# A change to a kernel

A Trainium2 kernel in raw Bass. Each change is traced through the code before it is run; then its result is given, and at the end why.

## The inputs

The reference program's inputs, by name, type and shape:

~~~text
L0_attn_x: float32 [8, 512, 128]
L0_attn_Wq: float32 [128, 1024]
L0_attn_Wk: float32 [128, 1024]
L0_attn_Wv: float32 [128, 1024]
L0_attn_pre_proj: float32 [16, 16]
L0_attn_post_proj: float32 [16, 16]
L0_attn_mem_k: float32 [16, 16, 64]
L0_attn_mem_v: float32 [16, 16, 64]
L0_attn_Wo: float32 [1024, 128]
L0_attn_bo: float32 [128]
L0_ffn_W1: float32 [8, 128, 256]
L0_ffn_b1: float32 [8, 256]
L0_ffn_W3: float32 [8, 128, 256]
L0_ffn_b3: float32 [8, 256]
L0_ffn_W2: float32 [8, 256, 128]
L0_ffn_b2: float32 [8, 128]
L0_ffn_Wg: float32 [128, 8]
L0_ffn_bg: float32 [8]
L0_ffn_Wf: float32 [128, 128]
L0_ffn_bf: float32 [128]
L1_attn_norm_w: float32 [128]
L1_attn_norm_b: float32 [128]
L1_attn_qkv_w: float32 [384, 128]
L1_attn_qkv_b: float32 [384]
L1_attn_proj_w: float32 [128, 128]
L1_attn_proj_b: float32 [128]
L1_ffn_Wr: float32 [128, 8]
L1_ffn_W1: float32 [8, 128, 512]
L1_ffn_b1: float32 [8, 512]
L1_ffn_W2: float32 [8, 512, 128]
L1_ffn_b2: float32 [8, 128]
~~~

## The kernel

This version passes the check below. Parts that the changes do not touch are left out, as marked.

~~~python
from contextlib import ExitStack
import numpy as np
import concourse.bass as bass
from concourse import mybir
F32 = mybir.dt.float32
BF16 = mybir.dt.bfloat16
ALU = mybir.AluOpType
ACT = mybir.ActivationFunctionType
AX = mybir.AxisListType
P = 128
B, T, C = 8, 512, 128
NT = T // P
H, DH, NM = 16, 64, 16
HC = H * DH // P
NIT = H // 2
E0, HID0 = 8, 256
E1, HID1 = 8, 512
HM1 = HID1 // P
CAP = int(T / E1 * 1.25)
EPS = 1e-5
MASKED = -3.3895313892515355e38
KEYS = NM + T
# ... lines 23 to 28 stand in the diff
        self.sem, self.per_row, self.preset = sem, per_row, preset
    def at(self, b, n):
        return b * self.per_row + (n + self.preset)
def build(nc, x, Wq, Wk, Wv, pre, post, mem_k, mem_v, Wo, bo, W1, b1, W3, b3, W2, b2, Wg, bg, Wf, bf,
          norm_w, norm_b, qkv_w, qkv_b, proj_w, proj_b, Wr, V1, c1, V2, c2, out):
    with ExitStack() as ctx:
# ... lines 35 to 41 left out
        tr = ps("tr", [P, 512])
        sa = ps("sa", [P, 512])
        mb = ps("mb", [P, 2, 512])
        x_next = sb("x_next", [P, NT, C])
# ... lines 46 to 53 left out
        b2f = sb("b2f", [E0 + 1, C])
        wg = sb("wg", [P, E0])
        bg_b = sb("bg_b", [P, E0])
# ... lines 57 to 60 left out
        c1c = sb("c1c", [P, E1, HM1])
        c2_b = sb("c2_b", [CAP, E1, C])
        qkvT = sb("qkvT", [P, 3, C])
# ... lines 64 to 68 left out
        ident = sb("ident", [P, P])
        ident_h = sb("ident_h", [P, P], BF16)
        causal = sb("causal", [P, P], BF16)
        before = sb("before", [P, P], BF16)
        ones_h = sb("ones_h", [P, P], BF16)
        slot_no = sb("slot_no", [P, CAP])
        ties0 = sb("ties0", [P, E0, E0])
# ... lines 76 to 84 left out
        one_hot = arena[:, 0:2560].rearrange("p (t e s) -> p t e s", t=NT, e=E1)
        weighted = arena[:, 2560:5120].rearrange("p (t e s) -> p t e s", t=NT, e=E1)
        backT = arena[0:CAP, 5120:9216].rearrange("p (e t) -> p e t", e=E1)
        y_slots = arena[0:CAP, 9216:10240].rearrange("p (e c) -> p e c", e=E1)
        xb = sb("xb", [P, NT, C])
# ... lines 90 to 93 left out
        xn = sb("xn", [P, NT, C])
        xnT = sb("xnT", [P, T])
        gates = sb("gates", [P, NT, E0 + 1])
        gatesT = sb("gatesT", [E0 + 1, T])
        lg = sb("lg", [P, NT, E0])
        pr = sb("pr", [P, NT, E0])
# ... lines 100 to 103 left out
        facc = sb("facc", [P, NT, C])
        mt_slot = sb("mt_slot", [P, 2, C])
        w13 = sb("w13", [P, 2, HID0])
        gv = sb("gv", [P, 2, KEYS])
# ... lines 108 to 110 left out
        den = sb("den", [P, 2])
# ... lines 112 to 122 left out
        x1 = sb("x1", [P, NT, C])
        sg = hh[:, 0, :].rearrange("p (t c) -> p t c", t=NT)
        hn = xb
        hT = attnT[:, 0, :]
        qk = attn[:, :, :].rearrange("p a (t k c) -> p (a t) k c", t=2, k=2)
        vT = hu[:, 1, :]
        cw = sb("cw", [P, C])
        cwT = sb("cwT", [P, C])
        cmax = sb("cmax", [P, 1])
        csum = sb("csum", [P, 1])
        aT = attnT[:, 1, :]
        s1 = sb("s1", [P, NT, C])
        chosen = sb("chosen", [P, NT, E1], BF16)
        pos = sb("pos", [P, NT, E1])
        bufT = kept[:, :, :].rearrange("p a n -> p (a n)")[:, 0:E1 * CAP].rearrange("p (e s) -> p e s", e=E1)
        hid = ex[:, :, :].rearrange("p a n -> p (a n)")[:, 0:2 * HM1 * CAP].rearrange("p (a m s) -> p a m s", a=2, m=HM1)
        y_out = sb("y_out", [P, NT, C])
# ... lines 140 to 145 left out
        x_loaded = Signal(sem("x_loaded"), 16)
        x_taken = Signal(sem("x_taken"), 1)
        def sig(name, per_row, preset=0):
            return Signal(sem(name), per_row, preset)
# ... lines 150 to 152 left out
        key0_ps = sig("key0_ps", 1)
        key0_ready = sig("key0_ready", 1)
        misc_ready = sig("misc_ready", NIT * MISC)
        misc_free = [sig(f"misc_free{i}", NIT * MISC // 2, 1) for i in range(2)]
        sc_ready = sig("sc_ready", NIT * UNITS)
# ... lines 158 to 168 left out
        mem_kept = sig("mem_kept", NIT * UNITS, 2)
# ... lines 170 to 172 left out
        xnT_ps = sig("xnT_ps", 3)
        xnT_ready = sig("xnT_ready", 3)
# ... lines 175 to 179 left out
        gatesT_ready = sig("gatesT_ready", 1)
        facc_ps = sig("facc_ps", 1)
        facc_ready = sig("facc_ready", 1)
# ... lines 183 to 190 stand in the diff
        v_ps = sig("v_ps", 1)
        vT_ready = sig("vT_ready", 1)
        cw_ps = sig("cw_ps", 1)
        cmax_ready = sig("cmax_ready", 1)
        cexp_done = sig("cexp_done", 1)
        cw_ready = sig("cw_ready", 1)
        cwT_ps = sig("cwT_ps", 1)
        cwT_ready = sig("cwT_ready", 1)
        aT_ps = sig("aT_ps", 1)
        aT_ready = sig("aT_ready", 1)
        proj_ps = sig("proj_ps", 1)
# ... lines 202 to 220 stand in the diff
            n = NM + P * (t + 1)
            at = 0 if n <= 512 else 512 - NM - 256
            flat = sc[:, 2 * (u % 2):2 * (u % 2) + 2, :].rearrange("p a n -> p (a n)")
            return flat[:, at:at + n], n
        def bank(i):
            return sc[:, i, :]
        def misc_done(b, it, name):
            return misc_ready.sem, misc_ready.at(b, it * MISC + MISCS.index(name) + 1)
        def misc_left(b, it, name):
            n = MISCS.index(name)
            return misc_free[n % 2].sem, misc_free[n % 2].at(b, it * (MISC // 2) + n // 2 + 1)
        N_A, N_B = 10, 23
        @block.sync
        def _(sp):
            sp.dma_start(wq_raw, Wq).then_inc(loaded_a, 16)
            sp.dma_start(wk_raw, Wk).then_inc(loaded_a, 16)
            sp.dma_start(wv_raw, Wv).then_inc(loaded_a, 16)
            sp.dma_start(wo_sb, Wo.rearrange("(c p) n -> p c n", p=P)).then_inc(loaded_a, 16)
# ... lines 239 to 243 left out
            sp.dma_start(kept[0:H, 0, 0:H], pre).then_inc(loaded_a, 16)
            sp.dma_start(kept[0:H, 1, 0:H], post).then_inc(loaded_a, 16)
            sp.dma_start(hh[:, 0, 0:C], Wf).then_inc(loaded_a, 16)
            sp.dma_start(x_next[:, :, :], x[0].rearrange("(t p) c -> p t c", p=P)).then_inc(x_loaded.sem, 16)
            n = 0
            def load(dst, src):
                nonlocal n
                sp.dma_start(dst, src).then_inc(loaded_b, 16)
# ... lines 252 to 276 left out
            sp.wait_ge(su_act, 6)
# ... lines 278 to 280 left out
            sp.dma_start(c1c[:, :, :], c1).then_inc(loaded_b, 16)
            sp.dma_start(c2_b[:, :, :].rearrange("p e c -> p (e c)"),
                         c2.rearrange("e c -> (e c)").rearrange("(a n) -> a n", a=1).partition_broadcast(CAP)
                         ).then_inc(loaded_b, 16)
            def store(b, row):
                sp.wait_ge(out_ready.sem, out_ready.at(b, 1))
                sp.dma_start(row.rearrange("(t p) c -> p t c", p=P), y_out[:, :, :]).then_inc(stored.sem, 16)
            with sp.Fori(0, B - 1) as b:
                sp.wait_ge(x_taken.sem, x_taken.at(b, 1))
# ... lines 290 to 295 stand in the diff
        @block.gpsimd
        def _(pool):
            pool.memset(ident[:, :], 0.0)
# ... lines 299 to 302 left out
            pool.memset(ties0[:, :, :], 1.0)
# ... lines 304 to 311 left out
            pool.drain()
            for m in (ident, ident_h):
                pool.affine_select(out=m[:, :], in_=m[:, :], compare_op=ALU.not_equal, fill=1.0,
                                   base=0, pattern=[[-1, P]], channel_multiplier=1)
            pool.affine_select(out=causal[:, :], in_=causal[:, :], compare_op=ALU.is_ge, fill=MASKED,
                               base=0, pattern=[[-1, P]], channel_multiplier=1)
            pool.affine_select(out=before[:, :], in_=before[:, :], compare_op=ALU.is_gt, fill=0.0,
                               base=0, pattern=[[1, P]], channel_multiplier=-1)
            pool.affine_select(out=ties0[:, :, :], in_=ties0[:, :, :], compare_op=ALU.is_gt, fill=0.0,
                               base=0, pattern=[[-1, E0], [1, E0]], channel_multiplier=0)
            pool.affine_select(out=ties1[:, :, :], in_=ties1[:, :, :], compare_op=ALU.is_gt, fill=0.0,
                               base=0, pattern=[[1, E1], [-1, E1]], channel_multiplier=0)
# ... lines 324 to 327 left out
            pool.drain()
# ... lines 329 to 332 left out
            for k in range(2):
                pool.tensor_copy(mt_slot[:, k, :], mt_all[:, 0, k, :]).then_inc(mt_ready[k].sem, 1)
            pool.tensor_copy(w13[:, :, :], w13_all[:, 0, :, :]).then_inc(w13_ready.sem, 4)
            pool.tensor_copy(gv[:, 0, 0:NM], g_all[:, 0, 0, :]).then_inc(g_ready[0].sem, 1)
# ... lines 337 to 344 stand in the diff
                    pool.wait_ge(tr_ready.sem, tr_ready.at(b, n - 2))
                    pool.nop(nofuse=True)
                    pool.tensor_scalar(attn[:, u % 2, 0:P * (t + 1)], kept[:, u % 2, NM:NM + P * (t + 1)],
                                       rden[:, u % 2:u % 2 + 1], 1.0, ALU.mult, ALU.mult
                                       ).then_inc(attn_ready.sem, 1)
                def next_m(it, k):
                    pool.nop(nofuse=True)
                    pool.tensor_copy(mt_slot[:, k:k + 1, :], mt_all[:, bass.ds(it + 1, 1), k, :]
                                     ).then_inc(mt_ready[k].sem, 1)
                def next_w13(it, side, m):
                    pool.wait_ge(*misc_done(b, it, ("h1_", "h3_")[side] + str(m)))
                    pool.nop(nofuse=True)
# ... lines 357 to 359 left out
                def step(it, first=False):
                    if first:
                        pool.wait_ge(key0_ps.sem, key0_ps.at(b, 1))
# ... lines 363 to 369 stand in the diff
                    pool.wait_ge(*misc_done(b, it, "keys1"))
                    next_m(it, 1)
# ... lines 372 to 376 left out
                    pool.tensor_copy(gv[:, 0:1, 0:NM], g_all[:, bass.ds(it + 1, 1), 0, :]).then_inc(g_ready[0].sem, 1)
# ... lines 378 to 383 left out
                step(0, first=True)
                with pool.Fori(1, NIT) as it:
# ... lines 386 to 395 stand in the diff
            def setup_copy(dst, src, pe_stage, scale=None):
                act.wait_ge(su_pe, pe_stage)
                ins = act.activation(dst, src, ACT.Copy, scale=1.0 if scale is None else scale)
# ... lines 399 to 401 left out
            for w, dst in ((0, wqT), (1, wkT), (2, wvT)):
                for half in range(2):
                    setup_copy(dst[:, 4 * half:4 * half + 4, :],
# ... lines 405 to 421 left out
            setup_copy(xnT[:, 0:E0], tr[:, 0:E0], stages.b2turned)
            setup_copy(b2f[0:E0, :], bank(2)[0:E0, 0:C], stages.b2folded)
            setup_copy(hT, bank(3), stages.qkvturned)
            assert step[0] == SU_ACT
            def evacuate(b, it, name, dst, bias=None):
                act.wait_ge(*misc_done(b, it, name))
                n = MISCS.index(name) % 2
                if bias is None:
                    ins = act.activation(dst, mb[:, n, :], ACT.Copy)
# ... lines 431 to 448 stand in the diff
                    evacuate(b, it, f"h1_{m}", h1[:, m, :], b1c[:, bass.ds(it, 1), m])
                def exps(it, u):
                    t, n = u % NT, it * UNITS + u + 1
                    src, w = score_slot(u, t)
                    act.wait_ge(nmax_ready.sem, nmax_ready.at(b, n))
                    act.activation(ex[:, u % 2, 0:w], src, ACT.Exp, bias=nmax[:, u % 2:u % 2 + 1]
                                   ).then_inc(exp_done.sem, 1)
                def values(it, k, first):
                    if not (first and k == 0):
                        act.wait_ge(av_done.sem, av_done.at(b, it * UNITS + (k - 1) * NT))
                    evacuate(b, it, f"values{k}", wv[:, :, k, :])
                def turned(it, u):
                    t, n = u % NT, it * UNITS + u + 1
                    act.wait_ge(rden_ready.sem, rden_ready.at(b, n))
                    act.activation(attn_mem[:, t, bass.ds(2 * it + u // NT, 1), :],
                                   kept[:, u % 2:u % 2 + 1, 0:NM], ACT.Copy, scale=rden[:, u % 2:u % 2 + 1]
                                   ).then_inc(mem_kept.sem, 1)
# ... lines 466 to 469 left out
                def tanhs(it, m):
                    act.wait_ge(*misc_left(b, it, f"h3_{m}"))
                    act.activation(ht[:, m, :], hu[:, m, :], ACT.Tanh, scale=0.5).then_inc(th_ready.sem, 1)
# ... lines 473 to 499 left out
                step(0, first=True)
                with act.Fori(1, NIT) as it:
# ... lines 502 to 512 stand in the diff
                act.activation(pr[:, :, :], lg[:, :, :], ACT.Exp).then_inc(gexp_done.sem, 1)
                act.wait_ge(xnT_ps.sem, xnT_ps.at(b, 3))
                act.activation(hT, bank(2), ACT.Copy).then_inc(xnT_ready.sem, 1)
                act.wait_ge(v_ps.sem, v_ps.at(b, 1))
                act.activation(vT, bank(3), ACT.Identity, bias=v_bias[:, 0:1]).then_inc(vT_ready.sem, 1)
                act.wait_ge(cmax_ready.sem, cmax_ready.at(b, 1))
                act.activation(cw[:, :], tr[:, 0:C], ACT.Exp, bias=cmax[:, 0:1], scale=float(1.0 / np.sqrt(T))
                               ).then_inc(cexp_done.sem, 1)
                act.wait_ge(cwT_ps.sem, cwT_ps.at(b, 1))
                act.activation(cwT[:, :], tr[:, 0:C], ACT.Copy).then_inc(cwT_ready.sem, 1)
                act.wait_ge(aT_ps.sem, aT_ps.at(b, 1))
                act.activation(aT, bank(2), ACT.Copy).then_inc(aT_ready.sem, 1)
                for half in range(2):
# ... lines 526 to 542 stand in the diff
            pre_col = ht[:, 1, 0:HC * H].rearrange("p (c h) -> p c h", c=HC)
            post_col = ht[:, 1, HC * H:2 * HC * H].rearrange("p (c h) -> p c h", c=HC)
# ... lines 545 to 571 left out
            dve.tensor_tensor(qk_bias[:, :, :].rearrange("p a c -> p (a c)"), bank(0)[:, 0:2 * C],
                              qk_bias[:, :, :].rearrange("p a c -> p (a c)"), ALU.add)
            dve.tensor_tensor(v_bias[:, :], bank(1)[:, 0:1], v_bias[:, :], ALU.add)
            dve.tensor_scalar(qkvT[:, :, :].rearrange("p a c -> p (a c)"), hT[:, 0:3 * C], cmax[:, 0:1], None, ALU.mult)
            dve.tensor_copy(projT[:, :], hT[:, 3 * C:4 * C])
            dve.tensor_copy(mt_all[:, NIT, :, :], mt_all[:, 0, :, :])
            dve.tensor_copy(g_all[:, NIT, :, :], g_all[:, 0, :, :])
            dve.drain()
            for s in (misc_free[0], misc_free[1], kept_ready, attn_ready, tr_ready, attnT_ready, av_done,
                      mem_kept, stored):
# ... lines 582 to 588 stand in the diff
                for t in range(NT):
# ... lines 590 to 595 stand in the diff
                                            ALU.subtract, ALU.mult)
                ins.then_inc(xn_ready.sem, 1)
            def softmax_top2(b, n, logits, bias, ties):
                dve.wait_ge(logit_ps.sem, logit_ps.at(b, n))
                if bias is None:
                    dve.tensor_copy(lg[:, :, :], logits)
                else:
                    dve.tensor_tensor(lg[:, :, :], logits, bias[:, :].unsqueeze(1).to_broadcast([P, NT, E0]), ALU.add)
                dve.drain()
                dve.tensor_reduce(red[:, :], lg[:, :, :], AX.X, ALU.max)
                dve.drain()
                dve.tensor_tensor(lg[:, :, :], lg[:, :, :], red[:, :].unsqueeze(2).to_broadcast([P, NT, E0]),
                                  ALU.subtract).then_inc(logit_ready.sem, 1)
                dve.wait_ge(gexp_done.sem, gexp_done.at(b, n))
                dve.tensor_reduce(red[:, :], pr[:, :, :], AX.X, ALU.add)
                dve.drain()
                dve.reciprocal(red[:, :], red[:, :])
                dve.drain()
                dve.tensor_tensor(pr[:, :, :], pr[:, :, :], red[:, :].unsqueeze(2).to_broadcast([P, NT, E0]), ALU.mult)
                dve.drain()
                other = pr[:, :, :].unsqueeze(2).to_broadcast([P, NT, E0, E0])
                own = pr[:, :, :].unsqueeze(3).to_broadcast([P, NT, E0, E0])
                dve.tensor_tensor(cmpa[:, :, :, :], other, own, ALU.is_gt)
                dve.tensor_tensor(cmpb[:, :, :, :], other, own, ALU.is_equal)
                dve.drain()
                dve.tensor_tensor(cmpb[:, :, :, :], cmpb[:, :, :, :],
                                  ties[:, :, :].unsqueeze(1).to_broadcast([P, NT, E0, E0]), ALU.mult)
                dve.drain()
                dve.tensor_tensor(cmpa[:, :, :, :], cmpa[:, :, :, :], cmpb[:, :, :, :], ALU.add)
                dve.drain()
                dve.tensor_reduce(rank[:, :, :], cmpa[:, :, :, :], AX.X, ALU.add)
# ... lines 627 to 650 stand in the diff
                    t, n = u % NT, it * UNITS + u + 1
                    src, w = score_slot(u, t)
                    dve.wait_ge(sc_ready.sem, sc_ready.at(b, n))
                    dve.nop(nofuse=True)
                    dve.max(top8[:, u % 2, :], src).then_inc(top_done.sem, 1)
                    dve.wait_ge(top_done.sem, top_done.at(b, n))
                    dve.tensor_scalar(nmax[:, u % 2:u % 2 + 1], top8[:, u % 2, 0:1], -1.0, None, ALU.mult
                                      ).then_inc(nmax_ready.sem, 1)
                def keep(it, u):
                    t, n = u % NT, it * UNITS + u + 1
                    src, w = score_slot(u, t)
                    dve.wait_ge(exp_done.sem, exp_done.at(b, n))
                    dve.wait_ge(attn_ready.sem, attn_ready.at(b, n - 2))
                    dve.wait_ge(mem_kept.sem, mem_kept.at(b, n - 2))
                    dve.scalar_tensor_tensor(out=kept[:, u % 2, 0:w], in0=src, scalar=top8[:, u % 2, 7:8],
                                             in1=ex[:, u % 2, 0:w], op0=ALU.is_ge, op1=ALU.mult,
                                             accum_out=den[:, u % 2:u % 2 + 1]).then_inc(kept_ready.sem, 1)
                    dve.wait_ge(kept_ready.sem, kept_ready.at(b, n))
                    dve.reciprocal(rden[:, u % 2:u % 2 + 1], den[:, u % 2:u % 2 + 1]).then_inc(rden_ready.sem, 1)
                def hidden3(it, m):
                    dve.wait_ge(*misc_done(b, it, f"h3_{m}"))
                    dve.wait_ge(*misc_left(b, it, f"h1_{m}"))
# ... lines 673 to 676 left out
                def silu(it, m):
                    dve.wait_ge(th_ready.sem, th_ready.at(b, it * 2 + m + 1))
                    dve.scalar_tensor_tensor(out=hh[:, m, :], in0=ht[:, m, :], scalar=1.0, in1=hu[:, m, :],
                                             op0=ALU.add, op1=ALU.mult).then_inc(hh_ready.sem, 1)
                def experts_out(it, half):
                    dve.wait_ge(*misc_done(b, it, f"out{half}"))
# ... lines 683 to 689 left out
                def step(it):
# ... lines 691 to 709 left out
                    experts_out(it, 0)
                    experts_out(it, 1)
# ... lines 712 to 726 stand in the diff
                dve.wait_ge(qk_ps.sem, qk_ps.at(b, 1))
                for j in range(2):
                    ins = dve.tensor_tensor(
                        qk[:, 2 * j:2 * j + 2, :, :].rearrange("p t a c -> p t (a c)"),
# ... lines 731 to 776 stand in the diff
            pe.wait_ge(consts, 1)
            pe.wait_ge(loaded_a, 16 * N_A)
# ... lines 779 to 854 left out
            for a in range(4):
                ins = pe.transpose(bank(3)[:, a * P:(a + 1) * P], qk[:, a, 0, :], ident[:, :])
            done(ins, stages.qkvturned)
            pe.wait_ge(su_act, SU_ACT)
            pe.matmul(bank(0)[:, 0:2 * C], csum[:, 0:1].to_broadcast([P, P]), hT[:, 0:2 * C], start=True, stop=True)
            done(pe.matmul(bank(1)[:, 0:1], hT[:, 2 * C:3 * C], csum[:, 0:1], start=True, stop=True), stages.biases)
            pe.wait_ge(su_dve, SU_DVE)
            def turn(dst_bank, src):
# ... lines 863 to 891 stand in the diff
                    for at, width, lhsT, rhs, start, stop in pieces:
                        ins = pe.matmul(mb[:, n % 2, at:at + width], lhsT, rhs, start=start, stop=stop)
                    ins.then_inc(misc_ready.sem, 1)
                def value_keys(it, k):
                    misc(it, ("keys0", "keys1")[k], [(0, T, mt_slot[:, k, :], xnT[:, :], True, True)])
                def values(it, k):
                    misc(it, f"values{k}", [(t * C, C, xnT[:, t * P:(t + 1) * P],
# ... lines 899 to 909 left out
                def scores(it, u):
                    t, n = u % NT, it * UNITS + u + 1
                    dst, w = score_slot(u, t)
# ... lines 913 to 920 left out
                    pe.matmul(dst[:, w - P:w], ident_h[:, :], causal[:, :], start=False, stop=True,
                              skip_group_check=True).then_inc(sc_ready.sem, 1)
                def turned(it, u):
# ... lines 924 to 926 left out
                    for j in range(t + 1):
                        ins = pe.transpose(tr[:, j * P:(j + 1) * P], attn[:, u % 2, j * P:(j + 1) * P], ident[:, :])
                    ins.then_inc(tr_ready.sem, 1)
                def attend(it, u):
                    t, n = u % NT, it * UNITS + u + 1
                    pe.wait_ge(attnT_ready.sem, attnT_ready.at(b, n))
                    for j in range(t + 1):
                        ins = pe.matmul(sa[:, t * C:(t + 1) * C], attnT[:, u % 2, j * P:(j + 1) * P],
                                        wv[:, j, u // NT % 2, :], start=False, stop=False, skip_group_check=True)
# ... lines 936 to 944 stand in the diff
                        turned(it, -2)
                    pe.wait_ge(mt_ready[1].sem, mt_ready[1].at(b, it))
                    value_keys(it, 1)
                    if not first:
# ... lines 949 to 951 left out
                    if not first:
# ... lines 953 to 964 left out
                    pe.wait_ge(*misc_left(b, it, "values0"))
                    attend(it, 0)
                    pe.wait_ge(g_ready[1].sem, g_ready[1].at(b, it + 1))
                    pe.wait_ge(*misc_left(b, it, "keys1"))
# ... lines 969 to 986 left out
                    pe.wait_ge(*misc_left(b, it, "values1"))
# ... lines 988 to 996 left out
                for g in range(2):
                    if g == 0:
                        pe.wait_ge(attnT_ready.sem, attnT_ready.at(b, NIT * UNITS))
# ... lines 1000 to 1010 left out
                turn(bank(0), xn).then_inc(xnT_ps.sem, 1)
                pe.wait_ge(xnT_ready.sem, xnT_ready.at(b, 2))
                for t in range(NT):
                    ins = pe.matmul(bank(1)[:, t * E1:(t + 1) * E1], xnT[:, t * P:(t + 1) * P], wr[:, :],
# ... lines 1015 to 1017 left out
                turn(bank(2), hn).then_inc(xnT_ps.sem, 1)
                pe.wait_ge(xnT_ready.sem, xnT_ready.at(b, 3))
                for t in range(NT):
# ... lines 1021 to 1049 stand in the diff
                                    start=True, stop=True)
                ins.then_inc(proj_ps.sem, 1)
                def expert_up(e):
# ... lines 1053 to 1059 stand in the diff
                    ins.then_inc(hid_ps.sem, 1)
                def back(e):
                    if e == 0:
                        pe.wait_ge(weighted_ready.sem, weighted_ready.at(b, 1))
                        pe.wait_ge(s1_ready.sem, s1_ready.at(b, 1))
                    if e >= 2:
                        pe.wait_ge(back_ready.sem, back_ready.at(b, e - 1))
                    for t in range(NT):
# ... lines 1068 to 1093 stand in the diff
    memr = 19
    b2turned, b2folded, qkvturned, biases = 28, 29, 30, 31
    act_memr = 23
    act_b2turned = 32
    def turned(self, w, half):
        return 2 * w + half + 1
# ... lines 1100 to 1133 left out
~~~

## The check

Each version is built for the chip and then run in the instruction-level simulator with its race detector on. The run must end, and the outputs must be finite and agree with the reference within bounds. A version can fail by a data race, a semaphore race, a deadlock, NaN or inf, wrong values, a read of memory that it has not written, or a refusal by the build. The simulator fills memory that was never written with NaN and refuses most reads of bytes that still belong to an earlier tile.

## Change 1, to the kernel above

~~~diff
--- before.py
+++ after.py
@@ -23,6 +23,8 @@
 UNITS = 2 * NT
 MISCS = ("keys1", "values0", "h1_0", "h3_0", "values1", "h1_1", "h3_1", "keys0", "out0", "out1")
 MISC = len(MISCS)
+START_AT = (1, 2, 3, 5, 6)
+PE_START_AT = (1, 2, 5, 6)
 assert E0 == NIT and C == P
 class Signal:
     def __init__(self, sem, per_row, preset=0):
@@ -183,8 +185,7 @@
         memT_ps = sig("memT_ps", 2)
         memT_ready = sig("memT_ready", 2)
         s0_ready = sig("s0_ready", 1)
-        z_ready = sig("z_ready", 1)
-        ez_ready = sig("ez_ready", 2)
+        gate_tanh = sig("gate_tanh", 3)
         x1_ready = sig("x1_ready", 1)
         qk_ps = sig("qk_ps", 1)
         qk_ready = sig("qk_ready", 1)
@@ -202,19 +203,18 @@
         s1_ready = sig("s1_ready", 1)
         chosen_ready = sig("chosen_ready", 1)
         pos_ps = sig("pos_ps", 1)
-        one_hot_ready = sig("one_hot_ready", 1)
+        one_hot_ready = sig("one_hot_ready", NT)
         weighted_ready = sig("weighted_ready", 1)
         buf_ps = sig("buf_ps", 2)
         buf_ready = sig("buf_ready", 2)
         back_ps = sig("back_ps", E1)
         back_ready = sig("back_ready", E1)
         hid_ps = sig("hid_ps", E1)
-        hid_act = sig("hid_act", E1)
-        hid_dve = sig("hid_dve", E1)
+        hid_ready = sig("hid_ready", E1)
         y_ps = sig("y_ps", 2)
         y_ready = sig("y_ready", 2)
-        comb_ps = sig("comb_ps", 1)
-        out_ready = sig("out_ready", 1)
+        comb_ps = sig("comb_ps", 2)
+        out_ready = sig("out_ready", 1, 1)
         stored = Signal(sem("stored"), 16, 16)
         block = ctx.enter_context(nc.Block())
         def score_slot(u, t):
@@ -290,6 +290,8 @@
                 sp.dma_start(x_next[:, :, :], x[bass.ds(b + 1, 1)].rearrange("o (t p) c -> p (o t) c", p=P)
                              ).then_inc(x_loaded.sem, 16)
                 store(b, out[bass.ds(b, 1)].rearrange("o t c -> (o t) c"))
+            sp.wait_ge(x_taken.sem, x_taken.at(B - 1, 1))
+            sp.dma_start(x_next[:, :, :], x[0].rearrange("(t p) c -> p t c", p=P)).then_inc(x_loaded.sem, 16)
             store(B - 1, out[B - 1])
             sp.wait_ge(stored.sem, stored.at(B - 1, 16))
         N_B += 2
@@ -337,8 +339,8 @@
             def root(b, n):
                 pool.wait_ge(var_ready.sem, var_ready.at(b, n))
                 pool.tensor_tensor(rstd[:, :], veps[:, :], neghalf[:, :], ALU.pow).then_inc(rstd_ready.sem, 1)
+            root(0, 1)
             with pool.Fori(0, B) as b:
-                root(b, 1)
                 def normalise(it, u):
                     t, n = u % NT, it * UNITS + u + 1
                     pool.wait_ge(rden_ready.sem, rden_ready.at(b, n))
@@ -363,7 +365,8 @@
                     else:
                         pool.wait_ge(*misc_done(b, it - 1, "keys0"))
                     next_m(it, 0)
-                    pool.wait_ge(sc_ready.sem, sc_ready.at(b, it * UNITS))
+                    if not first:
+                        pool.wait_ge(sc_ready.sem, sc_ready.at(b, it * UNITS))
                     pool.nop(nofuse=True)
                     pool.tensor_copy(gv[:, 1:2, 0:NM], g_all[:, bass.ds(it, 1), 1, :]).then_inc(g_ready[1].sem, 1)
                     normalise(it, 0)
@@ -386,10 +389,12 @@
                     step(it)
                 root(b, 2)
                 root(b, 3)
-                pool.wait_ge(one_hot_ready.sem, one_hot_ready.at(b, 1))
-                pool.tensor_tensor(weighted[:, :, :, :], one_hot[:, :, :, :],
-                                   pr[:, :, :].unsqueeze(3).to_broadcast([P, NT, E1, CAP]), ALU.mult
-                                   ).then_inc(weighted_ready.sem, 1)
+                for t in range(NT):
+                    pool.wait_ge(one_hot_ready.sem, one_hot_ready.at(b, t + 1))
+                    ins = pool.tensor_tensor(weighted[:, t, :, :], one_hot[:, t, :, :],
+                                             pr[:, t, :].unsqueeze(2).to_broadcast([P, E1, CAP]), ALU.mult)
+                ins.then_inc(weighted_ready.sem, 1)
+                root(b + 1, 1)
         @block.scalar
         def _(act):
             step = [0]
@@ -431,18 +436,26 @@
                 else:
                     ins = act.activation(dst, mb[:, n, :], ACT.Identity, bias=bias)
                 ins.then_inc(misc_free[n].sem, 1)
-            with act.Fori(0, B) as b:
+            def row_start(b):
                 act.wait_ge(xnT_ps.sem, xnT_ps.at(b, 1))
-                act.activation(xnT[:, :], bank(0), ACT.Copy).then_inc(xnT_ready.sem, 1)
+                act.activation(xnT[:, :], tr[:, :], ACT.Copy).then_inc(xnT_ready.sem, 1)
+                yield
                 act.wait_ge(key0_ps.sem, key0_ps.at(b, 1))
-                act.activation(gv[:, 0, NM:KEYS], mb[:, 0, :], ACT.Copy).then_inc(key0_ready.sem, 1)
+                act.activation(gv[:, 0, NM:KEYS], sa[:, :], ACT.Copy).then_inc(key0_ready.sem, 1)
+                yield
                 act.wait_ge(logit_ready.sem, logit_ready.at(b, 1))
                 act.activation(pr[:, :, :], lg[:, :, :], ACT.Exp).then_inc(gexp_done.sem, 1)
+                yield
                 act.wait_ge(gatesT_ps.sem, gatesT_ps.at(b, 1))
-                act.activation(gatesT[:, :], bank(2)[0:E0 + 1, :], ACT.Copy).then_inc(gatesT_ready.sem, 1)
+                act.activation(gatesT[:, :], tr[0:E0 + 1, :], ACT.Copy).then_inc(gatesT_ready.sem, 1)
+                yield
                 act.wait_ge(facc_ps.sem, facc_ps.at(b, 1))
-                act.activation(facc[:, :, :].rearrange("p t c -> p (t c)"), bank(3), ACT.Copy
+                act.activation(facc[:, :, :].rearrange("p t c -> p (t c)"), tr[:, :], ACT.Copy
                                ).then_inc(facc_ready.sem, 1)
+                yield
+            for _part in row_start(0):
+                pass
+            with act.Fori(0, B) as b:
                 def value_keys(it, k):
                     evacuate(b, it, ("keys0", "keys1")[k], gv[:, k, NM:KEYS])
                 def hidden1(it, m):
@@ -502,11 +515,11 @@
                     step(it)
                 turned(NIT, -2)
                 turned(NIT, -1)
+                act.wait_ge(*misc_left(b, NIT - 1, "out1"))
+                act.activation(sg[:, :, :], facc[:, :, :], ACT.Tanh, scale=0.5).then_inc(gate_tanh.sem, 1)
                 for g in range(2):
                     act.wait_ge(memT_ps.sem, memT_ps.at(b, g + 1))
                     act.activation(memT[:, g, :], bank(g), ACT.Copy).then_inc(memT_ready.sem, 1)
-                act.wait_ge(z_ready.sem, z_ready.at(b, 1))
-                act.activation(sg[:, :, :], facc[:, :, :], ACT.Exp, scale=-1.0).then_inc(ez_ready.sem, 1)
                 act.wait_ge(xnT_ps.sem, xnT_ps.at(b, 2))
                 act.activation(xnT[:, :], bank(0), ACT.Copy).then_inc(xnT_ready.sem, 1)
                 act.wait_ge(logit_ready.sem, logit_ready.at(b, 2))
@@ -526,17 +539,21 @@
                     act.wait_ge(buf_ps.sem, buf_ps.at(b, half + 1))
                     act.activation(bufT[:, 4 * half:4 * half + 4, :].rearrange("p e s -> p (e s)"),
                                    bank(half)[:, 0:4 * CAP], ACT.Copy).then_inc(buf_ready.sem, 1)
+                start = row_start(b + 1)
                 for e in range(E1):
                     act.wait_ge(hid_ps.sem, hid_ps.at(b, e + 1))
-                    for m in range(HM1 // 2):
+                    for m in range(HM1):
                         ins = act.activation(hid[:, e % 2, m, :], bank(e % 2)[:, m * CAP:(m + 1) * CAP], ACT.Relu,
                                              bias=c1c[:, e, m:m + 1])
-                    ins.then_inc(hid_act.sem, 1)
+                    ins.then_inc(hid_ready.sem, 1)
                     act.wait_ge(back_ps.sem, back_ps.at(b, e + 1))
                     act.activation(backT[:, e, :], bank(2 + e % 2)[0:CAP, :], ACT.Copy).then_inc(back_ready.sem, 1)
-                act.wait_ge(comb_ps.sem, comb_ps.at(b, 1))
-                act.activation(sg[:, :, :].rearrange("p t c -> p (t c)"), sa[:, :], ACT.Exp, scale=-1.0
-                               ).then_inc(ez_ready.sem, 1)
+                    if e in START_AT:
+                        next(start)
+                for half, z in enumerate((sa[:, 0:2 * C], bank(0)[:, 0:2 * C])):
+                    act.wait_ge(comb_ps.sem, comb_ps.at(b, half + 1))
+                    act.activation(sg[:, 2 * half:2 * half + 2, :].rearrange("p t c -> p (t c)"), z, ACT.Tanh, scale=0.5
+                                   ).then_inc(gate_tanh.sem, 1)
         @block.vector
         def _(dve):
             stages = SetupStages()
@@ -582,7 +599,7 @@
                 dve.memset(den[:, 0:1], 0.0).then_inc(s.sem, s.preset)
                 dve.drain()
             dve.memset(den[:, 1:2], 0.0).then_inc(su_dve, 1)
-            def norm(b, n, src, dst):
+            def variance(src):
                 for t in range(NT):
                     dve.bn_stats(stats[:, t, :], src[:, t, :])
                 dve.drain()
@@ -590,6 +607,7 @@
                     dve.bn_aggr(mv[:, t, :], stats[:, t, :])
                 dve.drain()
                 dve.tensor_scalar(veps[:, :], mv[:, :, 1], EPS, None, ALU.add).then_inc(var_ready.sem, 1)
+            def normed(b, n, src, dst):
                 dve.wait_ge(rstd_ready.sem, rstd_ready.at(b, n))
                 for t in range(NT):
                     ins = dve.tensor_scalar(dst[:, t, :], src[:, t, :], mv[:, t, 0:1], rstd[:, t:t + 1],
@@ -627,24 +645,25 @@
                 dve.drain()
                 dve.tensor_scalar(rank[:, :, :], rank[:, :, :], 1.5, None, ALU.is_lt)
                 dve.drain()
-            def gated(b, n, z, s, base, dst):
-                dve.wait_ge(ez_ready.sem, ez_ready.at(b, n))
-                dve.tensor_scalar(sg[:, :, :], sg[:, :, :], 1.0, None, ALU.add)
-                dve.drain()
-                dve.reciprocal(sg[:, :, :], sg[:, :, :])
-                dve.drain()
-                dve.tensor_tensor(sg[:, :, :], sg[:, :, :], z, ALU.mult)
-                dve.drain()
-                dve.tensor_tensor(sg[:, :, :], sg[:, :, :], s, ALU.mult)
-                dve.drain()
-                return dve.tensor_tensor(dst, sg[:, :, :], base, ALU.add)
-            with dve.Fori(0, B) as b:
+            def gate(g, z):
+                dve.scalar_tensor_tensor(out=g, in0=g, scalar=1.0, in1=z, op0=ALU.add, op1=ALU.mult)
+                dve.drain()
+            def gated(g, s, base, dst):
+                dve.scalar_tensor_tensor(out=g, in0=g, scalar=0.5, in1=s, op0=ALU.mult, op1=ALU.mult)
+                dve.drain()
+                return dve.tensor_tensor(dst, g, base, ALU.add)
+            def row_variance(b):
                 dve.wait_ge(x_loaded.sem, x_loaded.at(b, 16))
                 dve.tensor_copy(xb[:, :, :], x_next[:, :, :]).then_inc(x_taken.sem, 1)
                 dve.drain()
-                norm(b, 1, xb, xn)
-                softmax_top2(b, 1, bank(1)[:, 0:NT * E0].rearrange("p (t e) -> p t e", t=NT), bg_b, ties0)
+                variance(xb)
+            def row_gates(b):
+                softmax_top2(b, 1, tr[:, 0:NT * E0].rearrange("p (t e) -> p t e", t=NT), bg_b, ties0)
                 dve.tensor_tensor(gates[:, :, 0:E0], pr[:, :, :], rank[:, :, :], ALU.mult).then_inc(gates_ready.sem, 1)
+            row_variance(0)
+            normed(0, 1, xb, xn)
+            row_gates(0)
+            with dve.Fori(0, B) as b:
                 dve.wait_ge(facc_ready.sem, facc_ready.at(b, 1))
                 dve.nop(nofuse=True)
                 def top(it, u):
@@ -712,15 +731,17 @@
                     keep(it, 7)
                 with dve.Fori(0, NIT) as it:
                     step(it)
-                dve.drain()
-                dve.memset(den[:, 0:1], 0.0).then_inc(z_ready.sem, 1)
+                dve.wait_ge(gate_tanh.sem, gate_tanh.at(b, 1))
+                gate(sg[:, :, :], facc[:, :, :])
                 dve.wait_ge(s0_ready.sem, s0_ready.at(b, 1))
-                gated(b, 1, facc[:, :, :], sa[:, :].rearrange("p (t c) -> p t c", t=NT), xb[:, :, :], x1[:, :, :]
+                gated(sg[:, :, :], sa[:, :].rearrange("p (t c) -> p t c", t=NT), xb[:, :, :], x1[:, :, :]
                       ).then_inc(x1_ready.sem, 1)
                 dve.drain()
-                norm(b, 2, x1, xn)
-                dve.drain()
-                norm(b, 3, xn, hn)
+                variance(x1)
+                normed(b, 2, x1, xn)
+                dve.drain()
+                variance(xn)
+                normed(b, 3, xn, hn)
                 softmax_top2(b, 2, bank(1)[:, 0:NT * E1].rearrange("p (t e) -> p t e", t=NT), None, ties1)
                 dve.tensor_copy(chosen[:, :, :], rank[:, :, :]).then_inc(chosen_ready.sem, 1)
                 dve.tensor_tensor(s1[:, :, :], xn[:, :, :], pb_b[:, :].unsqueeze(1).to_broadcast([P, NT, C]), ALU.add)
@@ -731,46 +752,53 @@
                         mb[:, j, :].rearrange("p (t n) -> p t n", t=2),
                         qk_bias[:, :, :].rearrange("p a c -> p (a c)").unsqueeze(1).to_broadcast([P, 2, 2 * C]), ALU.add)
                 ins.then_inc(qk_ready.sem, 1)
-                dve.wait_ge(cw_ps.sem, cw_ps.at(b, 1))
-                dve.tensor_reduce(cmax[:, :], tr[:, 0:C], AX.X, ALU.max)
-                dve.drain()
-                dve.tensor_scalar(cmax[:, :], cmax[:, :], float(-1.0 / np.sqrt(T)), None, ALU.mult
-                                  ).then_inc(cmax_ready.sem, 1)
-                dve.wait_ge(cexp_done.sem, cexp_done.at(b, 1))
-                dve.tensor_reduce(csum[:, :], cw[:, :], AX.X, ALU.add)
-                dve.drain()
-                dve.reciprocal(csum[:, :], csum[:, :])
-                dve.drain()
-                dve.tensor_scalar(cw[:, :], cw[:, :], csum[:, 0:1], None, ALU.mult).then_inc(cw_ready.sem, 1)
                 dve.wait_ge(pos_ps.sem, pos_ps.at(b, 1))
                 dve.scalar_tensor_tensor(out=pos[:, :, :], in0=bank(1)[:, 64:64 + NT * E1].rearrange("p (t e) -> p t e", t=NT),
                                          scalar=1.0, in1=rank[:, :, :], op0=ALU.add, op1=ALU.mult)
                 dve.drain()
                 dve.tensor_scalar(pos[:, :, :], pos[:, :, :], -1.0, None, ALU.add)
                 dve.drain()
-                for t in range(NT):
-                    ins = dve.tensor_tensor(one_hot[:, t, :, :], slot_no[:, :].unsqueeze(1).to_broadcast([P, E1, CAP]),
-                                            pos[:, t, :].unsqueeze(2).to_broadcast([P, E1, CAP]), ALU.is_equal)
-                ins.then_inc(one_hot_ready.sem, 1)
+                def one_hots(t):
+                    dve.tensor_tensor(one_hot[:, t, :, :], slot_no[:, :].unsqueeze(1).to_broadcast([P, E1, CAP]),
+                                      pos[:, t, :].unsqueeze(2).to_broadcast([P, E1, CAP]), ALU.is_equal
+                                      ).then_inc(one_hot_ready.sem, 1)
+                one_hots(0)
+                dve.wait_ge(cw_ps.sem, cw_ps.at(b, 1))
+                dve.tensor_reduce(cmax[:, :], tr[:, 0:C], AX.X, ALU.max)
+                dve.drain()
+                dve.tensor_scalar(cmax[:, :], cmax[:, :], float(-1.0 / np.sqrt(T)), None, ALU.mult
+                                  ).then_inc(cmax_ready.sem, 1)
+                one_hots(1)
+                dve.wait_ge(cexp_done.sem, cexp_done.at(b, 1))
+                dve.tensor_reduce(csum[:, :], cw[:, :], AX.X, ALU.add)
+                dve.drain()
+                dve.reciprocal(csum[:, :], csum[:, :])
+                dve.drain()
+                dve.tensor_scalar(cw[:, :], cw[:, :], csum[:, 0:1], None, ALU.mult).then_inc(cw_ready.sem, 1)
+                one_hots(2)
+                one_hots(3)
+                row_variance(b + 1)
                 dve.wait_ge(proj_ps.sem, proj_ps.at(b, 1))
                 dve.tensor_tensor(s1[:, :, :].rearrange("p t c -> p (t c)"), bank(3),
                                   s1[:, :, :].rearrange("p t c -> p (t c)"), ALU.add).then_inc(s1_ready.sem, 1)
-                for e in range(E1):
-                    dve.wait_ge(hid_act.sem, hid_act.at(b, e + 1))
-                    for m in range(HM1 // 2, HM1):
-                        ins = dve.tensor_scalar(hid[:, e % 2, m, :], bank(e % 2)[:, m * CAP:(m + 1) * CAP],
-                                                c1c[:, e, m:m + 1], 0.0, ALU.add, ALU.max)
-                    ins.then_inc(hid_dve.sem, 1)
-                    if e % 4 == 3:
-                        half = e // 4
-                        dve.wait_ge(y_ps.sem, y_ps.at(b, half + 1))
-                        dve.tensor_tensor(y_slots[:, 4 * half:4 * half + 4, :].rearrange("p e c -> p (e c)"),
-                                          mb[0:CAP, half, :],
-                                          c2_b[:, 4 * half:4 * half + 4, :].rearrange("p e c -> p (e c)"), ALU.add
-                                          ).then_inc(y_ready.sem, 1)
+                dve.wait_ge(buf_ps.sem, buf_ps.at(b, 2))
+                normed(b + 1, 1, xb, xn)
+                dve.wait_ge(weighted_ready.sem, weighted_ready.at(b, 1))
+                row_gates(b + 1)
+                for half in range(2):
+                    dve.wait_ge(y_ps.sem, y_ps.at(b, half + 1))
+                    dve.tensor_tensor(y_slots[:, 4 * half:4 * half + 4, :].rearrange("p e c -> p (e c)"),
+                                      mb[0:CAP, half, :],
+                                      c2_b[:, 4 * half:4 * half + 4, :].rearrange("p e c -> p (e c)"), ALU.add
+                                      ).then_inc(y_ready.sem, 1)
                 dve.wait_ge(stored.sem, stored.at(b, 0))
-                gated(b, 2, sa[:, :].rearrange("p (t c) -> p t c", t=NT), s1[:, :, :], x1[:, :, :], y_out[:, :, :]
-                      ).then_inc(out_ready.sem, 1)
+                dve.nop(nofuse=True)
+                for half, z in enumerate((sa[:, 0:2 * C], bank(0)[:, 0:2 * C])):
+                    two = slice(2 * half, 2 * half + 2)
+                    dve.wait_ge(gate_tanh.sem, gate_tanh.at(b, 2 + half))
+                    gate(sg[:, two, :], z.rearrange("p (t c) -> p t c", t=2))
+                    ins = gated(sg[:, two, :], s1[:, two, :], x1[:, two, :], y_out[:, two, :])
+                ins.then_inc(out_ready.sem, 1)
         @block.tensor
         def _(pe):
             stages = SetupStages()
@@ -863,29 +891,38 @@
                 for t in range(NT):
                     ins = pe.transpose(dst_bank[:, t * P:(t + 1) * P], src[:, t, :], ident[:, :])
                 return ins
-            with pe.Fori(0, B) as b:
+            def row_start(b):
                 pe.wait_ge(xn_ready.sem, xn_ready.at(b, 1))
-                turn(bank(0), xn).then_inc(xnT_ps.sem, 1)
+                turn(tr, xn).then_inc(xnT_ps.sem, 1)
+                yield
                 pe.wait_ge(xnT_ready.sem, xnT_ready.at(b, 1))
                 for t in range(NT):
-                    ins = pe.matmul(bank(1)[:, t * E0:(t + 1) * E0], xnT[:, t * P:(t + 1) * P], wg[:, :],
+                    ins = pe.matmul(tr[:, t * E0:(t + 1) * E0], xnT[:, t * P:(t + 1) * P], wg[:, :],
                                     start=True, stop=True)
                 ins.then_inc(logit_ps.sem, 1)
                 pe.wait_ge(mt_ready[0].sem, mt_ready[0].at(b, 0))
-                pe.matmul(mb[:, 0, :], mt_slot[:, 0, :], xnT[:, :], start=True, stop=True).then_inc(key0_ps.sem, 1)
+                pe.matmul(sa[:, :], mt_slot[:, 0, :], xnT[:, :], start=True, stop=True).then_inc(key0_ps.sem, 1)
+                yield
                 pe.wait_ge(gates_ready.sem, gates_ready.at(b, 1))
                 for t in range(NT):
-                    ins = pe.transpose(bank(2)[0:E0 + 1, t * P:(t + 1) * P], gates[:, t, :], ident[:, :])
+                    ins = pe.transpose(tr[0:E0 + 1, t * P:(t + 1) * P], gates[:, t, :], ident[:, :])
                 ins.then_inc(gatesT_ps.sem, 1)
+                yield
                 pe.wait_ge(gatesT_ready.sem, gatesT_ready.at(b, 1))
                 for t in range(NT):
-                    ins = pe.matmul(bank(3)[:, t * C:(t + 1) * C], gatesT[:, t * P:(t + 1) * P], b2f[:, :],
+                    ins = pe.matmul(tr[:, t * C:(t + 1) * C], gatesT[:, t * P:(t + 1) * P], b2f[:, :],
                                     start=True, stop=True)
                 ins.then_inc(facc_ps.sem, 1)
+                yield
+            for _part in row_start(0):
+                pass
+            with pe.Fori(0, B) as b:
+                pe.wait_ge(key0_ready.sem, key0_ready.at(b, 1))
+                pe.wait_ge(facc_ready.sem, facc_ready.at(b, 1))
+                pe.wait_ge(out_ready.sem, out_ready.at(b, 0))
+                pe.nop(nofuse=True)
                 pe.matmul(sa[:, :], ones_row[:, :], bo_row[:, :, :].to_broadcast([1, NT, C]),
                           start=True, stop=False, skip_group_check=True)
-                pe.wait_ge(facc_ready.sem, facc_ready.at(b, 1))
-                pe.nop(nofuse=True)
                 def misc(it, name, pieces):
                     n = MISCS.index(name)
                     pe.wait_ge(misc_free[n % 2].sem, misc_free[n % 2].at(b, it * (MISC // 2) + n // 2))
@@ -936,9 +973,7 @@
                     ins.then_inc(av_done.sem, 1)
                 def step(it, first=False):
                     pe.wait_ge(g_ready[0].sem, g_ready[0].at(b, it))
-                    if first:
-                        pe.wait_ge(key0_ready.sem, key0_ready.at(b, 1))
-                    else:
+                    if not first:
                         pe.wait_ge(*misc_left(b, it - 1, "keys0"))
                     scores(it, 0)
                     if not first:
@@ -1021,29 +1056,34 @@
                     ins = pe.matmul(mb[:, t // 2, (t % 2) * 2 * C:(t % 2 + 1) * 2 * C], hT[:, t * P:(t + 1) * P],
                                     qkvT[:, 0:2, :].rearrange("p a c -> p (a c)"), start=True, stop=True)
                 ins.then_inc(qk_ps.sem, 1)
-                pe.matmul(bank(3), qkvT[:, 2, :], hT, start=True, stop=True).then_inc(v_ps.sem, 1)
-                pe.wait_ge(qk_ready.sem, qk_ready.at(b, 1))
-                for t in range(NT):
-                    ins = pe.matmul(tr[:, 0:C], qk[:, t, 0, :], qk[:, t, 1, :], start=(t == 0), stop=(t == NT - 1))
-                ins.then_inc(cw_ps.sem, 1)
                 pe.wait_ge(chosen_ready.sem, chosen_ready.at(b, 1))
                 for t in range(NT):
                     for s in range(t + 1):
                         ins = pe.matmul(bank(1)[:, 64 + t * E1:64 + (t + 1) * E1], before[:, :] if s == t else ones_h[:, :],
                                         chosen[:, s, :], start=(s == 0), stop=(s == t))
                 ins.then_inc(pos_ps.sem, 1)
+                pe.matmul(bank(3), qkvT[:, 2, :], hT, start=True, stop=True).then_inc(v_ps.sem, 1)
+                pe.wait_ge(qk_ready.sem, qk_ready.at(b, 1))
+                for t in range(NT):
+                    ins = pe.matmul(tr[:, 0:C], qk[:, t, 0, :], qk[:, t, 1, :], start=(t == 0), stop=(t == NT - 1))
+                ins.then_inc(cw_ps.sem, 1)
+                def gather(t):
+                    pe.wait_ge(one_hot_ready.sem, one_hot_ready.at(b, t + 1))
+                    for half in range(2):
+                        ins = pe.matmul(bank(half)[:, 0:4 * CAP], xn[:, t, :],
+                                        one_hot[:, t, 4 * half:4 * half + 4, :].rearrange("p e s -> p (e s)"),
+                                        start=(t == 0), stop=(t == NT - 1))
+                        if t == NT - 1:
+                            ins.then_inc(buf_ps.sem, 1)
+                gather(0)
                 pe.wait_ge(cw_ready.sem, cw_ready.at(b, 1))
                 pe.transpose(tr[:, 0:C], cw[:, :], ident[:, :]).then_inc(cwT_ps.sem, 1)
+                gather(1)
                 pe.wait_ge(cwT_ready.sem, cwT_ready.at(b, 1))
                 pe.wait_ge(vT_ready.sem, vT_ready.at(b, 1))
                 pe.matmul(bank(2), cwT[:, :], vT, start=True, stop=True).then_inc(aT_ps.sem, 1)
-                pe.wait_ge(one_hot_ready.sem, one_hot_ready.at(b, 1))
-                for half in range(2):
-                    for t in range(NT):
-                        ins = pe.matmul(bank(half)[:, 0:4 * CAP], xn[:, t, :],
-                                        one_hot[:, t, 4 * half:4 * half + 4, :].rearrange("p e s -> p (e s)"),
-                                        start=(t == 0), stop=(t == NT - 1))
-                    ins.then_inc(buf_ps.sem, 1)
+                gather(2)
+                gather(3)
                 pe.wait_ge(aT_ready.sem, aT_ready.at(b, 1))
                 for t in range(NT):
                     ins = pe.matmul(bank(3)[:, t * C:(t + 1) * C], aT[:, t * P:(t + 1) * P], projT[:, :],
@@ -1053,7 +1093,7 @@
                     if e < 2:
                         pe.wait_ge(buf_ready.sem, buf_ready.at(b, 2))
                     else:
-                        pe.wait_ge(hid_dve.sem, hid_dve.at(b, e - 1))
+                        pe.wait_ge(hid_ready.sem, hid_ready.at(b, e - 1))
                     for m in range(HM1):
                         ins = pe.matmul(bank(e % 2)[:, m * CAP:(m + 1) * CAP], v1_all[:, e, m * P:(m + 1) * P],
                                         bufT[:, e, :], start=True, stop=True)
@@ -1068,26 +1108,32 @@
                         ins = pe.transpose(bank(2 + e % 2)[0:CAP, t * P:(t + 1) * P], weighted[:, t, e, :], ident[:, :])
                     ins.then_inc(back_ps.sem, 1)
                 def expert_down(e):
-                    pe.wait_ge(hid_dve.sem, hid_dve.at(b, e + 1))
+                    pe.wait_ge(hid_ready.sem, hid_ready.at(b, e + 1))
                     for m in range(HM1):
                         ins = pe.matmul(mb[0:CAP, e // 4, (e % 4) * C:(e % 4 + 1) * C], hid[:, e % 2, m, :],
                                         v2_all[:, e, m, :], start=(m == 0), stop=(m == HM1 - 1))
                     if e % 4 == 3:
                         ins.then_inc(y_ps.sem, 1)
+                start = row_start(b + 1)
                 expert_up(0)
                 back(0)
                 for e in range(1, E1):
                     expert_up(e)
                     back(e)
                     expert_down(e - 1)
+                    if e in PE_START_AT:
+                        next(start)
                 expert_down(E1 - 1)
+                pe.wait_ge(key0_ready.sem, key0_ready.at(b + 1, 1))
                 pe.wait_ge(back_ready.sem, back_ready.at(b, E1))
                 pe.wait_ge(y_ready.sem, y_ready.at(b, 2))
                 for t in range(NT):
                     for e in range(E1):
-                        ins = pe.matmul(sa[:, t * C:(t + 1) * C], backT[:, e, t * P:(t + 1) * P], y_slots[:, e, :],
+                        ins = pe.matmul((sa, bank(0))[t // 2][:, t % 2 * C:(t % 2 + 1) * C],
+                                        backT[:, e, t * P:(t + 1) * P], y_slots[:, e, :],
                                         start=(e == 0), stop=(e == E1 - 1))
-                ins.then_inc(comb_ps.sem, 1)
+                    if t % 2:
+                        ins.then_inc(comb_ps.sem, 1)
 class SetupStages:
     memk, memv, postT, cols = 7, 8, 9, 10
     act_postT, act_cols = 9, 10
~~~

### Trace

1. The hunks in order:
 - Constants: START_AT has five entries, PE_START_AT has four.
 - Signals: z_ready and ez_ready become gate_tanh(3). one_hot_ready becomes NT per row, hid_act and hid_dve become hid_ready, comb_ps becomes 2 per row, and out_ready goes from (1) to (1, preset 1).
 - SP: one extra load of x[0] after the loop, before the last store.
 - Pool: root(0,1) hoisted, root(b+1,1) at the row's end, weighted made per t, and the sc_ready wait skipped on the first step.
 - ACT: row_start generator using tr and sa instead of bank(0), mb, bank(2), bank(3). Tanh gates. Relu over all HM1.
 - DVE setup: norm split into variance and normed; the preset loop's memset appears only as context.
 - DVE row: gate/gated rewritten, row_variance and row_gates hoisted and moved into the previous row's tail, one_hots split in four.
 - PE: row_start generator, a new out_ready wait at the row's top, pos matmuls moved earlier, gather(t), comb split over sa and bank(0).

2. Generator counts. ACT row_start has five yields and START_AT has five entries. PE row_start has four yields and PE_START_AT has four entries. No next() runs past its last yield, so nothing stops during tracing.

3. Does x_loaded reach its last value? The initial load gives 16, the loop b=0..6 gives seven more (128), and the extra load gives 144. row_variance(8) waits `x_loaded.at(8, 16)` = 8*16+16 = 144. The extra load waits x_taken >= 8, which row_variance(7) supplies in iteration b=6. The count closes.

4. Row 0 prologue, run by hand. DVE row_variance(0) waits x_loaded >= 16, takes xb, sets veps and increments var_ready. Pool root(0,1) answers with rstd_ready. normed(0,1) writes xn. PE turns xn into tr, ACT copies tr to xnT, PE writes logits into tr, then key0 into sa. DVE makes the gates, PE transposes them into tr, ACT copies gatesT, PE writes facc into tr, and ACT copies it. Each new tr write follows a consumer: the logits wait xnT_ready, gatesT waits gates_ready (DVE had read the logits), facc waits gatesT_ready. This chain makes progress.

5. PE then enters `with pe.Fori(0, B) as b:`. Its first waits at b=0 are key0_ready >= 1 and facc_ready >= 1, both met by ACT's prologue. The third is `pe.wait_ge(out_ready.sem, out_ready.at(b, 0))`. With `return b * self.per_row + (n + self.preset)` and `sig("out_ready", 1, 1)` that is 0*1 + (0+1) = 1. Question: who brings out_ready to 1 before row 0?

6. A preset in Signal only shifts the wait values; the semaphore must be raised by an instruction. The DVE setup does that with `.then_inc(s.sem, s.preset)`, over the list `(misc_free[0], misc_free[1], kept_ready, attn_ready, tr_ready, attnT_ready, av_done, mem_kept, stored)`. out_ready is not in it. Does the diff alter that list? The preceding hunk ends at offset +17 (-526,17 +539,21) and the hunk at the loop body is -582 +599, again +17. The list lines just above are printed and are outside both hunks. They stay as they are.

7. Could a left-out line raise it? In the kernel before, out_ready had preset 0 and SP's `store` waited b+1. An unseen additional increment would have let store(0) run before y_out was written, so the passing code could not contain one. The only printed increment is DVE's `ins.then_inc(out_ready.sem, 1)` at the row's end.

8. Does that increment depend on PE? DVE at b=0 passes facc_ready and enters step(0), where `dve.wait_ge(sc_ready.sem, ...)` needs a score unit. `scores` is issued by PE after its out_ready wait. DVE therefore cannot reach the end of row 0.

9. The other queues at that point:
 - ACT enters row 0 and waits on misc_ready or nmax_ready, which come from PE and DVE.
 - Pool passes key0_ps and then waits on rden_ready or misc_done.
 - SP loads x[1], then `store(0)` waits out_ready.at(0,1) = 0+1+1 = 2.
 No queue can increment out_ready, and the cycle is PE -> out_ready -> DVE -> sc_ready -> PE.

10. SP's value confirms the same missing unit. Even without PE's wait, store(0) needs 2 while row 0 gives 1. At the last row, store(7) needs 9 while eight rows give 8.

11. Remaining places. hn is xb: row_variance(b+1) overwrites xb after DVE has waited cw_ps(b), and PE had turned hn long before that. x1 had already consumed xb on DVE. Nothing open.

12. xn: normed(b+1,1) waits buf_ps >= 2 for the row. Both gather halves at t=3 increment it, and matmuls complete in program order. s1 had taken xn earlier on DVE. Ordered.

13. pr: row_gates(b+1) rewrites pr and lg after weighted_ready. The softmax's exp on ACT follows logit_ready from DVE, behind that wait. weighted_ready hangs only on t=3. Each Q7 core handles its own 16 partitions in order and completion joins all cores, so earlier t's are done for that core. Closed.

14. bank(0) for the second comb half: expert e=6 was the last user of bank(0), and `back_ready.at(b, E1)` comes from ACT after the e=7 relu. ACT is a strict FIFO, so the e=6 relu has read it. sa for the first half is guarded by the added key0_ready wait for b+1. Operands: gate and gated each have at most one PSUM tensor input, which VectorE allows, and the Pool's weighted product is all in SBUF.

15. Weighing. The prologue runs without a visible unordered access, and none of the new operands is illegal on its engine. The missing preset on out_ready stops PE at the top of row 0 on every schedule, before any tail overlap is reached. The forecast is a deadlock at PE's `out_ready.at(b, 0)` wait with b=0, the semaphore at 0 and the wait at 1.

Verdict before the run: it deadlocks (chance of passing: 3 in 100).

### Result

The version deadlocked.

~~~text
DeadlockException: Deadlock detected!
simulate(): machine quiescent with 6 timeline(s) still parked — deadlock:
  Core 0: DVE waits for PE, PE waits for DVE.
  The program has branches, so an instruction said to be still to come may never run.
  Core 0: DVE is stuck at I-1184 (EventSemaphore, just before kernel.py:674): sc_ready (Sem118) is 0 and must be >= 1. PE I-1969 (Matmult, kernel.py:958) would add 1, but comes 5 instructions after I-1956, where PE is stuck; 15 more instructions would add to it.
  Core 0: PE is stuck at I-1956 (EventSemaphore, just before kernel.py:924): out_ready (Sem176) is 0 and must be >= 1. DVE I-1583 (TensorTensor, kernel.py:654) would add 1, but comes 222 instructions after I-1184, where DVE is stuck.
  Core 0: PL is stuck at I-180 (EventSemaphore, just before kernel.py:349): rden_ready (Sem123) is 0 and must be >= 1. DVE I-1197 (Reciprocal, kernel.py:688) would add 1, but comes 6 instructions after I-1184, where DVE is stuck; 7 more instructions would add to it.
  Core 0: ACT is stuck at I-557 (Activation, kernel.py:467): nmax_ready (Sem120) is 0 and must be >= 1. DVE I-1187 (TensorScalarPtr, kernel.py:676) would add 1, but comes 2 instructions after I-1184, where DVE is stuck; 7 more instructions would add to it.
  Core 0: SP is stuck at I-2729 (FusedRegOps, just before kernel.py:287): out_ready (Sem176) is 0 and must be >= 2. DVE I-1583 (TensorTensor, kernel.py:654) would add 1, but comes 222 instructions after I-1184, where DVE is stuck.
~~~

## Trying a fix

Steps 5 and 6 found it: PE at I-1956 needs `out_ready` >= 1 and it is 0, while DVE at I-1184 needs `sc_ready` from PE. The added preset in `sig("out_ready", 1, 1)` was never raised; the setup list must raise it, which also serves SP's wait for 2.

~~~diff
--- before.py
+++ after.py
@@ -596,5 +596,5 @@
             dve.drain()
             for s in (misc_free[0], misc_free[1], kept_ready, attn_ready, tr_ready, attnT_ready, av_done,
-                      mem_kept, stored):
+                      mem_kept, stored, out_ready):
                 dve.memset(den[:, 0:1], 0.0).then_inc(s.sem, s.preset)
                 dve.drain()
~~~

The setup now adds 1, so PE's row b wait for b+1 counts the preset and b finished rows, and `store(b)` waits for b+2, reaching 9 at the last row. PE passes row 0, and later rows still keep `sa` and `bank(0)` from being overwritten too early. The overlapped tails have not yet run, so a hidden race in them is the risk; the printed waits appear to order them. Chance of passing: 88 in 100.

The patched version passed the check.

The run confirms that setup's extra 1 closes the count: the simulator ran all eight rows, overlapped tails included, and found neither a race nor wrong values; the patched version was not run on a chip. The patch cures the fault and gives up no overlap or part of the change. PE's wait keeps its work, as it still holds the loop body of row b + 1 until DVE has read row b's sums in `sa` and `bank(0)`. No other printed place needs mending.

## Why change 1 failed

The deciding rule is that each awaited value needs an increment that is not itself behind the wait; it follows from the code and the message. Before the change `out_ready` had no preset, and only SP's store waited for it. PE's first writes of a row stood behind `xn_ready`, which DVE raised only after the previous row's `gated`. A chip would hang too (not run): the Trainium skill's page on debugging hangs names unsatisfiable semaphore waits as a cause.

The trace in hindsight. The forecast before the first run was right, and steps 5 to 8 decided it. The sums hold on recount: `x_loaded` reaches 144, `store(0)` needs 2 and `store(7)` needs 9 against 8. Step 9 left two waits as alternatives, partly because the step bodies are left out; the message settles them as `nmax_ready` for ACT and `rden_ready` for Pool. Step 7 closed the left-out lines by inference, and the message's count of 0 bears it out. The deadlock comes before the overlaps of steps 11 to 14; the patched version keeps those lines and passed the simulator.

To carry over. When a change gives a semaphore a preset that only shifts the values waited for, check that setup raises that same semaphore by the preset, and ask who can increment it before the first wait of row 0.
